# A change to a kernel

A Trainium2 kernel in Tile for eight cores. Each change is traced through the code before it is run; then its result is given, and at the end why.

## The inputs

From the reference program:

~~~python
kernel_name = 'mk_flamingo_gated_d1_seqx_r2_573eb0'
~~~

The reference program's inputs, by name, type and shape, before any split over the cores:

~~~text
x: bfloat16 [16, 512, 1024]
ctx_2048: bfloat16 [16, 512, 1024]
g_xattn: bfloat16 [1]
g_ffn: bfloat16 [1]
L0_xattn_ssm_kernel: bfloat16 [64, 1024]
L0_xattn_D: bfloat16 [64]
L0_ffn_gate_w: bfloat16 [1024, 7]
L0_ffn_expert_bias: bfloat16 [7]
L0_ffn_shared_w1: bfloat16 [1, 1024, 1024]
L0_ffn_shared_w2: bfloat16 [1, 512, 1024]
L0_ffn_routed_w1: bfloat16 [7, 1024, 1024]
L0_ffn_routed_w2: bfloat16 [7, 512, 1024]
~~~

## The kernel

This version passes the check below.

~~~python
import concourse.bass as bass
import concourse.tile as tile
from concourse import mybir
from concourse.kernels.custom_comms.mesh import tile_mesh_allgather_device
F32 = mybir.dt.float32
BF = mybir.dt.bfloat16
F16 = mybir.dt.float16
U16 = mybir.dt.uint16
I32 = mybir.dt.int32
OP = mybir.AluOpType
AF = mybir.ActivationFunctionType
AX = mybir.AxisListType
ALL = ("core_a", "core_b", "hbm")
GROUPS = [list(range(8))]
E = 7
CAP = 8192 // E
C = 192
ZROW = E * 1024
def input_shard_spec():
    return {
        "x": (None, ALL, None),
        "ctx_2048": (None, ALL, None),
        "L0_xattn_ssm_kernel": (ALL, None),
        "L0_xattn_D": (ALL,),
    }
def vw(t, off, dims):
    b = t[:]
    return bass.AP(b.tensor, b.offset + off, [list(b.ap[0])] + [list(d) for d in dims])
def kernel(tc, ins, outs):
    nc = tc.nc
    x, ctx = ins["x"], ins["ctx_2048"]
    out = outs[0]
    V, S, G, PE = nc.vector, nc.scalar, nc.gpsimd, nc.tensor
    kpad = nc.dram_tensor("kpad", [8, 1152], F16, kind="Internal")
    xgd = nc.dram_tensor("xgd", [ZROW, 1024], BF, kind="Internal")
    ydram = nc.dram_tensor("ydram", [ZROW + 1, 1024], BF, kind="Internal")
    mine = nc.dram_tensor("mine", [1024 * 1024], BF, kind="Internal")
    every = nc.dram_tensor("every", [8 * 1024 * 1024], BF, kind="Internal")
    cst = tc.alloc_tile_pool(name="cst", bufs=1)
    per = tc.alloc_tile_pool(name="per", bufs=1)
    idb = cst.tile([128, 128], BF, name="idb")
    idf = cst.tile([128, 128], F32, name="idf")
    onef = cst.tile([128, 128], F32, name="onef")
    V.memset(onef[:], 1.0)
    G.affine_select(idf[:], onef[:], [[-1, 128]], OP.is_equal, 0.0, base=0, channel_multiplier=1)
    V.tensor_copy(idb[:], idf[:])
    gx = cst.tile([128, 1], BF, name="gx")
    gf = cst.tile([128, 1], BF, name="gf")
    nc.sync.dma_start(gx[:], ins["g_xattn"][:].partition_broadcast(128))
    nc.sync.dma_start(gf[:], ins["g_ffn"][:].partition_broadcast(128))
    tgx = cst.tile([128, 1], F32, name="tgx")
    tgf = cst.tile([128, 1], F32, name="tgf")
    S.activation(tgx[:], gx[:], AF.Tanh)
    S.activation(tgf[:], gf[:], AF.Tanh)
    gwb = cst.tile([128, 8, E], BF, name="gwb")
    nc.sync.dma_start(gwb[:], ins["L0_ffn_gate_w"][:, :].rearrange("(a p) e -> p a e", p=128))
    gwf = cst.tile([128, 8, E], F32, name="gwf")
    V.tensor_copy(gwf[:], gwb[:])
    ebb = cst.tile([128, E], BF, name="ebb")
    nc.sync.dma_start(ebb[:], ins["L0_ffn_expert_bias"][:].partition_broadcast(128))
    eb = cst.tile([128, E], F32, name="eb")
    V.tensor_copy(eb[:], ebb[:])
    kb = cst.tile([8, 1024], BF, name="kb")
    db = cst.tile([8, 1], BF, name="db")
    nc.sync.dma_start(kb[:], ins["L0_xattn_ssm_kernel"][:, :])
    nc.sync.dma_start(db[:], ins["L0_xattn_D"][:].rearrange("(h o) -> h o", o=1))
    kp = cst.tile([8, 1152], F16, name="kp")
    V.memset(kp[:], 0.0)
    V.tensor_copy(kp[:, 128:1152], kb[:])
    V.tensor_tensor(kp[:, 128:129], kb[:, 0:1], db[:], OP.add)
    nc.sync.dma_start(kpad[:, :], kp[:])
    base = per.tile([128, 8, 1024], BF, name="base")
    xnn = per.tile([128, 8, 1024], BF, name="xnn")
    xnT = per.tile([128, 8, 1024], BF, name="xnT")
    raw = per.tile([128, 8, E], F32, name="raw")
    mean = per.tile([128, 8], F32, name="mean")
    rinv = per.tile([128, 8], F32, name="rinv")
    ws1 = per.tile([128, 8, 1024], BF, name="ws1")
    ws2 = per.tile([128, 4, 1024], BF, name="ws2")
    zb = per.tile([128, 1024], BF, name="zb")
    G.memset(zb[:], 0.0)
    att = tc.alloc_tile_pool(name="att", bufs=2)
    at1 = tc.alloc_tile_pool(name="at1", bufs=1)
    kvp = tc.alloc_tile_pool(name="kvp", bufs=2)
    fgp = tc.alloc_tile_pool(name="fgp", bufs=1)
    sm = tc.alloc_tile_pool(name="sm", bufs=2)
    psA = tc.alloc_tile_pool(name="psA", bufs=4, space=bass.MemoryType.PSUM)
    psB = tc.alloc_tile_pool(name="psB", bufs=2, space=bass.MemoryType.PSUM)
    psT = tc.alloc_tile_pool(name="psT", bufs=2, space=bass.MemoryType.PSUM)
    Fb = [fgp.tile([128, 2 * 768], F32, name=f"Fb{i}") for i in range(2)]
    for f in Fb:
        G.memset(f[:], 0.0)
    st8 = [dict() for _ in range(8)]
    def load(h):
        D = st8[h]
        hs = slice(h * 8, h * 8 + 8)
        D["cn"] = cn = at1.tile([128, 1024], BF, name="cn")
        D["xa"] = xa = at1.tile([128, 1024], BF, name="xa")
        nc.sync.dma_start(cn[:], ctx[:, hs, :])
        nc.sync.dma_start(xa[:], x[:, hs, :])
        D["T"] = T = att.tile([128, 1024], F16, name="T")
        kp_ap = kpad[:, :]
        nc.sync.dma_start(T[:], bass.AP(kp_ap.tensor, kp_ap.offset + h * 1152 + 1, [[1, 128], [1, 1024]]))
    def prep_ln(h):
        D = st8[h]
        D["cr"] = cr = at1.tile([128, 8, 128], BF, name="cr")
        S.copy(cr[:], vw(D["cn"], 127, [[128, 8], [-1, 128]]))
        xa = D["xa"]
        st = sm.tile([128, 2, 6], F32, name="st")
        mv = sm.tile([128, 2], F32, name="mv")
        for i in range(2):
            V.bn_stats(st[:, i, :], xa[:, i * 512:(i + 1) * 512])
        V.bn_aggr(mv[:], st[:])
        ve = sm.tile([128, 1], F32, name="ve")
        V.tensor_single_scalar(ve[:], mv[:, 1:2], 1e-5, OP.add)
        sd = sm.tile([128, 1], F32, name="sd")
        S.activation(sd[:], ve[:], AF.Sqrt)
        rs = sm.tile([128, 1], F32, name="rs")
        V.reciprocal(rs[:], sd[:])
        V.tensor_tensor(rs[:], rs[:], tgx[:], OP.mult)
        nb = sm.tile([128, 1], F32, name="nb")
        V.scalar_tensor_tensor(nb[:], mv[:, 0:1], -1.0, rs[:], OP.mult, OP.mult)
        D["qn"] = qn = at1.tile([128, 1024], F32, name="qn")
        S.activation(qn[:], xa[:], AF.Identity, bias=nb[:], scale=rs[:])
    def prep_k(h):
        D = st8[h]
        D["kT"] = kT = att.tile([128, 8, 128], BF, name="kT")
        pk = psT.tile([128, 8, 128], BF, name="pk", tag="tr")
        for lb in range(8):
            PE.transpose(pk[:, lb, :], D["cr"][:, lb, :], idb[:])
        S.copy(kT[:].rearrange("p a (j b) -> p a j b", b=16), pk[:].rearrange("p a (b j) -> p a j b", b=16))
    def prep_x(h):
        D = st8[h]
        D["xT"] = xT = att.tile([128, 8, 128], BF, name="xT")
        px = psT.tile([128, 8, 128], BF, name="px", tag="tr")
        for lb in range(8):
            PE.transpose(px[:, lb, :], D["xa"][:, lb * 128:(lb + 1) * 128], idb[:])
        S.copy(xT[:].rearrange("p a (j b) -> p a j b", b=16), px[:].rearrange("p a (b j) -> p a j b", b=16))
    def prep_q(h, hf):
        D = st8[h]
        if hf == 0:
            D["q2"] = att.tile([128, 8, 192], F32, name="q2")
        q2 = D["q2"]
        pq = psT.tile([128, 4, 128], F32, name="pq", tag="tr")
        for i in range(4):
            lb = hf * 4 + i
            PE.transpose(pq[:, i, :], D["qn"][:, lb * 128:(lb + 1) * 128], idf[:])
        pv = pq[:].rearrange("p a (b j) -> p a j b", b=16)
        q2v = q2[:, hf * 4:hf * 4 + 4, :].rearrange("p a (j b) -> p a j b", b=16)
        S.copy(q2v[:, :, 0:8, :], pv)
        S.copy(q2v[:, :, 8:12, :], pv[:, :, 0:4, :])
    def prep_s(h):
        D = st8[h]
        kT = D["kT"]
        D["kh"] = kh = at1.tile([128, 8, 192], BF, name="kh")
        D["kl"] = kl = at1.tile([128, 8, 192], BF, name="kl")
        khu, kTu = kh[:].bitcast(U16), kT[:].bitcast(U16)
        V.tensor_single_scalar(khu[:, :, 0:128], kTu, 0xFFE0, OP.bitwise_and)
        V.tensor_single_scalar(khu[:, :, 128:192], kTu[:, :, 0:64], 0xFFE0, OP.bitwise_and)
        V.tensor_tensor(kl[:, :, 0:128], kT[:], kh[:, :, 0:128], OP.subtract)
        V.tensor_tensor(kl[:, :, 128:192], kT[:, :, 0:64], kh[:, :, 0:64], OP.subtract)
        D["kvs"] = [kvp.tile([128, 8, 576], F16, name=nm) for nm in ("kvh", "kvl")]
    def prep_kv(h, hf):
        D = st8[h]
        kT = D["kT"]
        a = hf * 4
        for kv, src in zip(D["kvs"], (D["kh"], D["kl"])):
            V.tensor_tensor(
                vw(kv, a * 576, [[576, 4], [128, 4], [1, 128]]),
                vw(kT, a * 128, [[128, 4], [0, 4], [1, 128]]),
                vw(src, a * 192, [[192, 4], [16, 4], [1, 128]]), OP.mult)
            V.tensor_tensor(kv[:, a:a + 4, 512:576], kT[:, a:a + 4, 0:64], src[:, a:a + 4, 64:128], OP.mult)
    def conv(h, hooks):
        D = st8[h]
        T, kvs, q2, xT = D["T"], D["kvs"], D["q2"], D["xT"]
        D["x1"] = x1 = att.tile([128, 8, 128], F32, name="x1")
        B = psB.tile([128, 8, 64], F32, name="B")
        for lo in range(8):
            A = psA.tile([128, 512], F32, name="A")
            n = 2 * (lo + 1)
            k = 0
            for li in range(lo + 1):
                w = T[:, (lo - li) * 128:(lo - li + 1) * 128]
                for kv in kvs:
                    PE.matmul(A[:], w, kv[:, li, 0:512], start=(k == 0), stop=(k == n - 1))
                    PE.matmul(B[:, lo, :], w, kv[:, li, 512:576], start=(k == 0), stop=(k == n - 1))
                    k += 1
            i = lo % 2
            if i == 0:
                F = Fb[(lo // 2) % 2]
                GH = att.tile([128, 2, 512], F32, name="GH")
            V.tensor_tensor(
                vw(F, i * 768, [[192, 4], [1, 128]]), A[:].rearrange("p (d x) -> p d x", d=4),
                vw(q2, lo * 192, [[0, 4], [1, 128]]), OP.mult)
            V.tensor_tensor(
                GH[:, i, 0:384].rearrange("p (d x) -> p d x", d=3), A[:, 128:512].rearrange("p (d x) -> p d x", d=3),
                vw(q2, lo * 192 + 16, [[16, 3], [1, 128]]), OP.mult)
            if i == 1:
                V.tensor_tensor(
                    vw(GH, 384, [[512, 2], [64, 2], [1, 64]]), vw(B, (lo - 1) * 64, [[64, 2], [0, 2], [1, 64]]),
                    vw(q2, (lo - 1) * 192 + 64, [[192, 2], [64, 2], [1, 64]]), OP.mult)
                F2 = vw(F, 0, [[768, 2], [1, 704]])
                s1 = sm.tile([128, 2, 352], F32, name="s1")
                s2 = sm.tile([128, 2, 256], F32, name="s2")
                G.tensor_tensor(s1[:], F2[:, :, 0:352], F2[:, :, 352:704], OP.add)
                G.tensor_tensor(s2[:], GH[:, :, 0:256], GH[:, :, 256:512], OP.add)
                t1 = sm.tile([128, 2, 176], F32, name="t1")
                G.tensor_tensor(t1[:], s1[:, :, 0:176], s1[:, :, 176:352], OP.add)
                t2 = sm.tile([128, 2, 128], F32, name="t2")
                G.tensor_tensor(t2[:], s2[:, :, 0:128], s2[:, :, 128:256], OP.add)
                G.tensor_tensor(t1[:, :, 0:48], t1[:, :, 0:48], t1[:, :, 128:176], OP.add)
                G.tensor_tensor(t1[:, :, 0:128], t1[:, :, 0:128], t2[:], OP.add)
                D.setdefault("t1s", {})[lo] = t1
            for f in hooks.get(lo, ()):
                f()
    def fin_x1(h, lo):
        D = st8[h]
        t1 = D["t1s"][lo]
        V.tensor_tensor(D["x1"][:, lo - 1:lo + 1, :], t1[:, :, 0:128], D["xT"][:, lo - 1:lo + 1, :], OP.add)
    def post_t(h):
        D = st8[h]
        D["ss"] = ss = sm.tile([128, 4], F32, name="ss")
        for hf in range(2):
            xh = psT.tile([128, 4, 128], F32, name="xh", tag="tr")
            for i in range(4):
                PE.transpose(xh[:, i, :], D["x1"][:, hf * 4 + i, :], idf[:])
            xf = xh[:].rearrange("p a t -> p (a t)")
            sqj = sm.tile([128, 512], BF, name="sqj")
            S.activation(sqj[:], xf, AF.Square, accum_out=ss[:, 2 + hf:3 + hf])
            S.activation(base[:, h, hf * 512:(hf + 1) * 512], xf, AF.Identity, accum_out=ss[:, hf:hf + 1])
    def post_g(h):
        D = st8[h]
        ss = D["ss"]
        pr = psT.tile([128, 8], F32, name="pr", tag="tr")
        for lb in range(8):
            PE.matmul(pr[:, 0:E], D["x1"][:, lb, :], gwf[:, lb, :], start=(lb == 0), stop=(lb == 7))
        m = mean[:, h:h + 1]
        V.tensor_scalar(m, ss[:, 0:1], ss[:, 1:2], 1.0 / 1024, OP.add, OP.mult)
        q = sm.tile([128, 1], F32, name="q")
        V.tensor_scalar(q[:], ss[:, 2:3], ss[:, 3:4], 1.0 / 1024, OP.add, OP.mult)
        m2 = sm.tile([128, 1], F32, name="m2")
        V.tensor_tensor(m2[:], m, m, OP.mult)
        V.tensor_tensor(q[:], q[:], m2[:], OP.subtract)
        V.tensor_scalar(q[:], q[:], 0.0, 1e-5, OP.max, OP.add)
        S.activation(q[:], q[:], AF.Sqrt)
        V.reciprocal(rinv[:, h:h + 1], q[:])
        D["nm"] = nm = sm.tile([128, 1], F32, name="nm")
        V.scalar_tensor_tensor(nm[:], m, -1.0, rinv[:, h:h + 1], OP.mult, OP.mult)
        V.tensor_copy(raw[:, h, :], pr[:, 0:E])
    def post_n(h):
        S.activation(xnn[:, h, :], base[:, h, :], AF.Identity, bias=st8[h]["nm"][:], scale=rinv[:, h:h + 1])
    def post_x(h):
        pn = psT.tile([128, 8, 128], BF, name="pn", tag="tr")
        for lb in range(8):
            PE.transpose(pn[:, lb, :], xnn[:, h, lb * 128:(lb + 1) * 128], idb[:])
        S.copy(xnT[:, :, h * 128:(h + 1) * 128], pn[:])
    load(0)
    prep_ln(0)
    prep_k(0)
    prep_s(0)
    prep_x(0)
    prep_kv(0, 0)
    prep_q(0, 0)
    prep_kv(0, 1)
    prep_q(0, 1)
    load(1)
    nc.sync.dma_start(ws1[:], ins["L0_ffn_shared_w1"][0, :, :].rearrange("(a p) f -> p a f", p=128))
    nc.sync.dma_start(ws2[:], ins["L0_ffn_shared_w2"][0, :, :].rearrange("(a p) f -> p a f", p=128))
    for e in range(E):
        for r in range(8):
            nc.sync.dma_start(xgd[e * 1024 + r * 128:e * 1024 + (r + 1) * 128, :], zb[:])
    nc.sync.dma_start(ydram[ZROW:ZROW + 1, :], zb[0:1, :])
    for h in range(8):
        hk = {i: [] for i in range(8)}
        if h > 0:
            hk[1].append(lambda: fin_x1(h - 1, 7))
            hk[4].append(lambda: post_t(h - 1))
            hk[5].append(lambda: post_g(h - 1))
            hk[6].append(lambda: post_n(h - 1))
            hk[7].append(lambda: post_x(h - 1))
        hk[2].append(lambda: fin_x1(h, 1))
        hk[4].append(lambda: fin_x1(h, 3))
        hk[6].append(lambda: fin_x1(h, 5))
        if h < 7:
            hk[1].insert(0, lambda: prep_ln(h + 1))
            hk[2].append(lambda: prep_k(h + 1))
            hk[3].append(lambda: (prep_s(h + 1), prep_x(h + 1)))
            hk[4].insert(0, lambda: (prep_q(h + 1, 0), prep_kv(h + 1, 0)))
            hk[5].insert(0, lambda: prep_q(h + 1, 1))
            hk[6].append(lambda: prep_kv(h + 1, 1))
        if h < 6:
            hk[5].append(lambda: load(h + 2))
        conv(h, hk)
    fin_x1(7, 7)
    post_t(7)
    post_g(7)
    post_n(7)
    post_x(7)
    for p in (psT, psB, psA, sm, fgp, kvp, at1, att):
        p.release()
    rt = tc.alloc_tile_pool(name="rt", bufs=1)
    psR = tc.alloc_tile_pool(name="psR", bufs=2, space=bass.MemoryType.PSUM)
    pg = psR.tile([128, 8], F32, name="pg", tag="r")
    for lb in range(8):
        PE.matmul(pg[:, 0:E], onef[:], gwf[:, lb, :], start=(lb == 0), stop=(lb == 7))
    gs = rt.tile([128, E], F32, name="gs")
    V.tensor_copy(gs[:], pg[:, 0:E])
    lg = rt.tile([128, 8, E], F32, name="lg")
    tmp = rt.tile([128, 8, E], F32, name="tmp")
    V.tensor_tensor(tmp[:], vw(mean, 0, [[1, 8], [0, E]]), vw(gs, 0, [[0, 8], [1, E]]), OP.mult)
    V.tensor_tensor(lg[:], raw[:, :, 0:E], tmp[:], OP.subtract)
    V.tensor_tensor(lg[:], lg[:], vw(rinv, 0, [[1, 8], [0, E]]), OP.mult)
    V.tensor_tensor(lg[:], lg[:], vw(eb, 0, [[0, 8], [1, E]]), OP.add)
    V.tensor_single_scalar(lg[:], lg[:], -80.0, OP.max)
    aff = rt.tile([128, 8, E], F32, name="aff")
    S.activation(aff[:], lg[:], AF.Exp, scale=-1.0)
    V.tensor_single_scalar(aff[:], aff[:], 1.0, OP.add)
    V.reciprocal(aff[:], aff[:])
    rank = rt.tile([128, 8, E], F32, name="rank")
    G.iota(rank[:], [[0, 8], [-1, E]], base=8, channel_multiplier=0, allow_small_or_imprecise_dtypes=True)
    cur = rt.tile([128, 8, E], F32, name="cur")
    V.tensor_copy(cur[:], aff[:])
    mask = rt.tile([128, 8, E], F32, name="mask")
    oh = rt.tile([128, 8, E], F32, name="oh")
    mx = rt.tile([128, 8], F32, name="mx")
    mxb = vw(mx, 0, [[1, 8], [0, E]])
    for r in range(2):
        V.tensor_reduce(mx[:], cur[:], AX.X, OP.max)
        V.tensor_tensor(oh[:], cur[:], mxb, OP.is_equal)
        V.tensor_tensor(oh[:], oh[:], rank[:], OP.mult)
        V.tensor_reduce(mx[:], oh[:], AX.X, OP.max)
        V.tensor_tensor(oh[:], oh[:], mxb, OP.is_equal)
        if r == 0:
            V.tensor_copy(mask[:], oh[:])
            V.scalar_tensor_tensor(cur[:], oh[:], -4.0, cur[:], OP.mult, OP.add)
        else:
            V.tensor_tensor(mask[:], mask[:], oh[:], OP.add)
    sc = rt.tile([128, 8, 8], F32, name="sc")
    V.memset(sc[:], -1.0)
    V.tensor_tensor(tmp[:], aff[:], mask[:], OP.mult)
    V.scalar_tensor_tensor(sc[:, 0:E, :].rearrange("p e h -> p h e"), mask[:], -1.0, tmp[:], OP.add, OP.add)
    po = psR.tile([64, 128], F32, name="po", tag="r")
    PE.transpose(po[:], sc[:].rearrange("p e h -> p (e h)"), idf[:])
    own = rt.tile([64, 128], F32, name="own")
    V.tensor_copy(own[:], po[:])
    alls = rt.tile([64, 8, 128], F32, name="alls")
    tile_mesh_allgather_device(tc, alls[:], own[:], "R p f -> S p R f", replica_groups=GROUPS)
    blk = rt.tile([64, 64], F32, name="blk")
    low = rt.tile([64, 64], F32, name="low")
    V.memset(blk[:], 1.0)
    G.affine_select(blk[:], blk[:], [[-8, 8], [0, 8]], OP.is_ge, 0.0, base=0, channel_multiplier=1)
    G.affine_select(blk[:], blk[:], [[8, 8], [0, 8]], OP.is_ge, 0.0, base=7, channel_multiplier=-1)
    G.affine_select(low[:], blk[:], [[1, 64]], OP.is_gt, 0.0, base=0, channel_multiplier=-1)
    wp = tc.alloc_tile_pool(name="wp", bufs=1)
    ring = [(ws1, ws2)] + [(wp.tile([128, 8, 1024], BF, name=f"wa{i}"), wp.tile([128, 4, 1024], BF, name=f"wb{i}")) for i in range(2)]
    hp = tc.alloc_tile_pool(name="hp", bufs=2)
    psH = tc.alloc_tile_pool(name="psH", bufs=4, space=bass.MemoryType.PSUM)
    psY = tc.alloc_tile_pool(name="psY", bufs=2, space=bass.MemoryType.PSUM)
    def load_w(e):
        a, b = ring[(e + 1) % 3]
        nc.sync.dma_start(a[:], ins["L0_ffn_routed_w1"][e, :, :].rearrange("(a p) f -> p a f", p=128))
        nc.sync.dma_start(b[:], ins["L0_ffn_routed_w2"][e, :, :].rearrange("(a p) f -> p a f", p=128))
        return a, b
    wts_ = [load_w(0), load_w(1)]
    w1, w2 = ws1, ws2
    for tg in range(2):
        hT = hp.tile([128, 4, 512], BF, name="hT")
        for ft in range(4):
            p1 = psH.tile([128, 512], F32, name="p1", tag="h")
            p2 = psH.tile([128, 512], F32, name="p2", tag="h")
            for p, f in ((p2, ft + 4), (p1, ft)):
                for lb in range(8):
                    PE.matmul(p[:], w1[:, lb, f * 128:(f + 1) * 128], xnT[:, lb, tg * 512:(tg + 1) * 512], start=(lb == 0), stop=(lb == 7))
            sl = hp.tile([128, 512], F32, name="sl")
            S.activation(sl[:], p2[:], AF.Silu)
            V.scalar_tensor_tensor(hT[:, ft, :], p1[:], tgf[:], sl[:], OP.mult, OP.mult)
        for i in range(4):
            h = tg * 4 + i
            for dh in range(2):
                py = psY.tile([128, 512], F32, name="py", tag="y")
                for ft in range(4):
                    PE.matmul(py[:], hT[:, ft, i * 128:(i + 1) * 128], w2[:, ft, dh * 512:(dh + 1) * 512], start=(ft == 0), stop=False)
                PE.matmul(py[:], idb[:], base[:, h, dh * 512:(dh + 1) * 512], start=False, stop=True)
                S.copy(base[:, h, dh * 512:(dh + 1) * 512], py[:])
    allf = alls[:].rearrange("p c f -> p (c f)")
    junk = rt.tile([64, 1024], BF, name="junk")
    cnt = rt.tile([64, 1], F32, name="cnt")
    tt = rt.tile([64, 1], F32, name="tt")
    V.memset(tt[:], 0.5)
    def count(thr):
        V.tensor_scalar(junk[:], allf, thr[:], None, OP.is_ge, OP.add, accum_out=cnt[:])
        pc = psR.tile([64, 1], F32, name="pc", tag="r")
        PE.matmul(pc[:], blk[:], cnt[:], start=True, stop=True)
        return pc
    u = rt.tile([64, 1], F32, name="u")
    for k in range(1, 25):
        pc = count(tt)
        st_ = 2.0 ** -k
        V.tensor_scalar(u[:], pc[:], float(CAP), st_, OP.is_ge, OP.mult)
        V.scalar_tensor_tensor(tt[:], u[:], -st_ + (st_ / 2 if k < 24 else 0.0), tt[:], OP.add, OP.add)
    thi = rt.tile([64, 1], F32, name="thi")
    V.tensor_single_scalar(thi[:], tt[:], 2.0 ** -24, OP.add)
    pc = count(thi)
    need = rt.tile([64, 1], F32, name="need")
    V.tensor_scalar(need[:], pc[:], -1.0, float(CAP), OP.mult, OP.add)
    tie = rt.tile([64, 8, 128], F32, name="tie")
    V.tensor_scalar(tie[:], alls[:], thi[:], None, OP.is_lt)
    V.scalar_tensor_tensor(tie[:], alls[:], tt[:], tie[:], OP.is_ge, OP.mult)
    r1 = rt.tile([64, 16, 8], F32, name="r1")
    V.tensor_reduce(r1[:], tie[:].rearrange("p c (j b) -> p b c j", b=16), AX.X, OP.add)
    r1f = r1[:].rearrange("p b c -> p (b c)")
    pt = psR.tile([64, 128], F32, name="pt", tag="r")
    PE.matmul(pt[:], blk[:], r1f, start=True, stop=True)
    zz = rt.tile([64, 128], F32, name="zz")
    V.memset(zz[:], 0.0)
    r2 = rt.tile([64, 128], F32, name="r2")
    V.tensor_copy(r2[:], pt[:])
    inc = rt.tile([64, 128], F32, name="inc")
    V.tensor_tensor_scan(inc[:], r2[:], zz[:], 0.0, OP.add, OP.add)
    V.tensor_tensor(inc[:], inc[:], r2[:], OP.subtract)
    pl = psR.tile([64, 128], F32, name="pl", tag="r")
    PE.matmul(pl[:], low[:], r1f, start=True, stop=True)
    off = rt.tile([64, 16, 8], F32, name="off")
    V.tensor_tensor(off[:].rearrange("p b c -> p (b c)"), inc[:], pl[:], OP.add)
    pid = nc.vector.partition_id()
    cj = rt.tile([64, 8, 16], F32, name="cj")
    V.tensor_copy(cj[:, 0, :], off[:].rearrange("p b c -> p c b")[:, bass.ds(pid, 1), :])
    sure = rt.tile([64, 128], F32, name="sure")
    tio = rt.tile([64, 8, 16], F32, name="tio")
    tiof = tio[:].rearrange("p j b -> p (j b)")
    V.tensor_scalar(sure[:], own[:], thi[:], None, OP.is_ge)
    V.tensor_scalar(tiof, own[:], tt[:], None, OP.is_ge)
    V.tensor_tensor(tiof, tiof, sure[:], OP.subtract)
    for j in range(1, 8):
        V.tensor_tensor(cj[:, j, :], cj[:, j - 1, :], tio[:, j - 1, :], OP.add)
    kept = rt.tile([64, 128], F32, name="kept")
    V.scalar_tensor_tensor(kept[:], cj[:].rearrange("p j b -> p (j b)"), need[:], tiof, OP.is_lt, OP.mult)
    V.tensor_tensor(kept[:], kept[:], sure[:], OP.add)
    inc2 = rt.tile([64, 128], F32, name="inc2")
    V.tensor_tensor_scan(inc2[:], kept[:], zz[:], 0.0, OP.add, OP.add)
    pf = psR.tile([64, 1], F32, name="pf", tag="r")
    PE.matmul(pf[:], low[:], inc2[:, 127:128], start=True, stop=True)
    offs = rt.tile([64, 1], F32, name="offs")
    V.tensor_copy(offs[:], pf[:])
    pos = rt.tile([64, 128], F32, name="pos")
    V.tensor_scalar(pos[:], inc2[:], offs[:], None, OP.add)
    V.tensor_tensor(pos[:], pos[:], kept[:], OP.mult)
    V.tensor_single_scalar(pos[:], pos[:], -1.0, OP.add)
    pp = psR.tile([128, 64], F32, name="pp", tag="r")
    PE.transpose(pp[:], pos[:], idf[0:64, 0:64])
    posT = rt.tile([128, 8, 8], F32, name="posT")
    V.tensor_copy(posT[:].rearrange("p e h -> p (e h)"), pp[:])
    phys = rt.tile([128, E, 8], F32, name="phys")
    pk_ = posT[:, 0:E, :]
    kp_ = rt.tile([128, E, 8], F32, name="kp_")
    V.tensor_single_scalar(kp_[:], pk_, 0.0, OP.is_ge)
    eo = rt.tile([128, E, 8], F32, name="eo")
    G.iota(eo[:], [[1024, E], [0, 8]], base=-ZROW, channel_multiplier=0, allow_small_or_imprecise_dtypes=True)
    V.tensor_tensor(phys[:], pk_, eo[:], OP.add)
    V.tensor_tensor(phys[:], phys[:], kp_[:], OP.mult)
    pht = phys[:].rearrange("p e h -> p h e")
    rows = rt.tile([128, 2, 8], F32, name="rows")
    wts = rt.tile([128, 2, 8], F32, name="wts")
    ph2 = rt.tile([128, 8, E], F32, name="ph2")
    V.tensor_copy(ph2[:], pht)
    eqw = rt.tile([128, 8, E], F32, name="eqw")
    for r in range(2):
        V.tensor_reduce(rows[:, r, :], ph2[:], AX.X, OP.min)
        V.tensor_tensor(eqw[:], ph2[:], vw(rows, r * 8, [[1, 8], [0, E]]), OP.is_equal)
        V.tensor_tensor(tmp[:], eqw[:], aff[:], OP.mult)
        V.tensor_reduce(wts[:, r, :], tmp[:], AX.X, OP.add)
        if r == 0:
            V.tensor_single_scalar(eqw[:], eqw[:], -1.0, OP.mult)
            V.scalar_tensor_tensor(ph2[:], eqw[:], 1.0, ph2[:], OP.add, OP.mult)
    V.tensor_single_scalar(wts[:], wts[:], tgf[:], OP.mult)
    rowi = rt.tile([128, 2, 8], I32, name="rowi")
    V.tensor_single_scalar(rowi[:], rows[:], float(ZROW), OP.add)
    for h in range(8):
        for r in range(2):
            G.indirect_dma_start(
                xgd[:, :], bass.IndirectOffsetOnAxis(ap=rowi[:, r, h:h + 1], axis=0), xnn[:, h, :], None,
                bounds_check=ZROW - 1, oob_is_err=False)
    for e in range(E):
        if e + 2 < E:
            wts_.append(load_w(e + 2))
        w1, w2 = wts_[e]
        xr0 = hp.tile([128, 1024], BF, name="xr0")
        xr1 = hp.tile([C - 128, 1024], BF, name="xr1")
        nc.sync.dma_start(xr0[:], xgd[e * 1024:e * 1024 + 128, :])
        nc.sync.dma_start(xr1[:], xgd[e * 1024 + 128:e * 1024 + C, :])
        xg = hp.tile([128, 8, C], BF, name="xg")
        for hf in range(2):
            pt_ = psR.tile([128, 4, C], BF, name="pt_", tag="r")
            for i in range(4):
                lb = hf * 4 + i
                PE.transpose(pt_[:, i, 0:128], xr0[:, lb * 128:(lb + 1) * 128], idb[:])
                PE.transpose(pt_[:, i, 128:C], xr1[:, lb * 128:(lb + 1) * 128], idb[0:C - 128, 0:C - 128])
            V.tensor_copy(xg[:, hf * 4:hf * 4 + 4, :], pt_[:])
        hr = hp.tile([128, 4, C], BF, name="hr")
        for ft in range(4):
            p1 = psH.tile([128, C], F32, name="p1r", tag="h")
            p2 = psH.tile([128, C], F32, name="p2r", tag="h")
            for p, f in ((p2, ft + 4), (p1, ft)):
                for lb in range(8):
                    PE.matmul(p[:], w1[:, lb, f * 128:(f + 1) * 128], xg[:, lb, :], start=(lb == 0), stop=(lb == 7))
            sl = hp.tile([128, C], F32, name="slr")
            S.activation(sl[:], p2[:], AF.Silu)
            V.tensor_tensor(hr[:, ft, :], p1[:], sl[:], OP.mult)
        for s0, sn in ((0, 128), (128, C - 128)):
            yr = hp.tile([128, 1024], BF, name="yr")
            for dh in range(2):
                py = psY.tile([128, 512], F32, name="pyr", tag="y")
                for ft in range(4):
                    PE.matmul(py[0:sn, :], hr[:, ft, s0:s0 + sn], w2[:, ft, dh * 512:(dh + 1) * 512], start=(ft == 0), stop=(ft == 3))
                S.copy(yr[0:sn, dh * 512:(dh + 1) * 512], py[0:sn, :])
            nc.sync.dma_start(ydram[e * 1024 + s0:e * 1024 + s0 + sn, :], yr[0:sn, :])
    fin = tc.alloc_tile_pool(name="fin", bufs=3)
    mv2 = mine[:].rearrange("(h p d) -> h p d", h=8, p=128)
    for h in range(8):
        ys = []
        for r in range(2):
            y = fin.tile([128, 1024], BF, name=f"y{r}")
            G.indirect_dma_start(y[:], None, ydram[:, :], bass.IndirectOffsetOnAxis(ap=rowi[:, r, h:h + 1], axis=0))
            ys.append(y)
        o = fin.tile([128, 1024], BF, name="o")
        V.scalar_tensor_tensor(o[:], ys[0][:], wts[:, 0, h:h + 1], base[:, h, :], OP.mult, OP.add)
        V.scalar_tensor_tensor(o[:], ys[1][:], wts[:, 1, h:h + 1], o[:], OP.mult, OP.add)
        nc.sync.dma_start(mv2[h, :, :], o[:])
    tile_mesh_allgather_device(tc, every[:], mine[:], None, replica_groups=GROUPS)
    ev = every[:].rearrange("(c h j b d) -> c h j b d", c=8, h=8, j=8, b=16)
    ov = out.rearrange("b (c h j) d -> c h j b d", c=8, h=8)
    for c in range(8):
        for h in range(8):
            (nc.sync if h % 2 else nc.scalar).dma_start(ov[c, h, :, :, :], ev[c, h, :, :, :])
    for p in (fin, psY, psH, hp, wp, psR, rt, per, cst):
        p.release()
~~~

## The check

Each version is built for the chip and then run in the instruction-level simulator with its race detector on. The run must end, and the outputs must be finite and agree with the reference within bounds. A version can fail by a data race, a semaphore race, a deadlock, NaN or inf, wrong values, a read of memory that it has not written, or a refusal by the build. The simulator fills memory that was never written with NaN and refuses most reads of bytes that still belong to an earlier tile. Tile gives a tile its slot at its first write; tiles of one tag take their slots in the order in which the code first writes them, while other ready work may be reordered; a deadlock over slots is found when the kernel is built. The race detector takes semaphore waits and drains, with what follows from them, as order. Queue order serves between TensorE's matmuls and transposes, except in the row-tile case below; on another engine it does not order a compute instruction's write after an earlier compute instruction's read, whatever the distance. It also counts as data races, when nothing orders them, two engines on one PSUM bank and 32-partition quadrant, reads included; two matmuls from different row tiles of one tiling mode into one bank and quadrant; and two Pool instructions in which different Q7 cores both read or both write the same 16 partitions, the cores being counted from each operand's start partition. A wait on an engine's compute instruction covers its earlier compute instructions. Most reads of SBUF or PSUM bytes last written under another tensor's name are refused, padding included.

## Change 1, to the kernel above

~~~diff
--- before.py
+++ after.py
@@ -1,6 +1,8 @@
 import concourse.bass as bass
 import concourse.tile as tile
 from concourse import mybir
+from concourse.kernels.custom_comms.operand import get_peer_info
+from concourse.libnrt import ArmIdentity
 from concourse.kernels.custom_comms.mesh import tile_mesh_allgather_device
 F32 = mybir.dt.float32
 BF = mybir.dt.bfloat16
@@ -23,6 +25,9 @@
         "L0_xattn_ssm_kernel": (ALL, None),
         "L0_xattn_D": (ALL,),
     }
+CORE = {a.logical: a.pa for a in (ArmIdentity(k, n=128) for k in range(128))}
+def route(src, dst):
+    return get_peer_info(CORE[src], CORE[dst])
 def vw(t, off, dims):
     b = t[:]
     return bass.AP(b.tensor, b.offset + off, [list(b.ap[0])] + [list(d) for d in dims])
@@ -30,12 +35,11 @@
     nc = tc.nc
     x, ctx = ins["x"], ins["ctx_2048"]
     out = outs[0]
+    pid = nc.partition_id()
     V, S, G, PE = nc.vector, nc.scalar, nc.gpsimd, nc.tensor
     kpad = nc.dram_tensor("kpad", [8, 1152], F16, kind="Internal")
     xgd = nc.dram_tensor("xgd", [ZROW, 1024], BF, kind="Internal")
     ydram = nc.dram_tensor("ydram", [ZROW + 1, 1024], BF, kind="Internal")
-    mine = nc.dram_tensor("mine", [1024 * 1024], BF, kind="Internal")
-    every = nc.dram_tensor("every", [8 * 1024 * 1024], BF, kind="Internal")
     cst = tc.alloc_tile_pool(name="cst", bufs=1)
     per = tc.alloc_tile_pool(name="per", bufs=1)
     idb = cst.tile([128, 128], BF, name="idb")
@@ -422,7 +426,6 @@
     PE.matmul(pl[:], low[:], r1f, start=True, stop=True)
     off = rt.tile([64, 16, 8], F32, name="off")
     V.tensor_tensor(off[:].rearrange("p b c -> p (b c)"), inc[:], pl[:], OP.add)
-    pid = nc.vector.partition_id()
     cj = rt.tile([64, 8, 16], F32, name="cj")
     V.tensor_copy(cj[:, 0, :], off[:].rearrange("p b c -> p c b")[:, bass.ds(pid, 1), :])
     sure = rt.tile([64, 128], F32, name="sure")
@@ -514,23 +517,39 @@
                     PE.matmul(py[0:sn, :], hr[:, ft, s0:s0 + sn], w2[:, ft, dh * 512:(dh + 1) * 512], start=(ft == 0), stop=(ft == 3))
                 S.copy(yr[0:sn, dh * 512:(dh + 1) * 512], py[0:sn, :])
             nc.sync.dma_start(ydram[e * 1024 + s0:e * 1024 + s0 + sn, :], yr[0:sn, :])
+    for p in (psY, psH, hp, wp):
+        p.release()
     fin = tc.alloc_tile_pool(name="fin", bufs=3)
-    mv2 = mine[:].rearrange("(h p d) -> h p d", h=8, p=128)
-    for h in range(8):
-        ys = []
-        for r in range(2):
-            y = fin.tile([128, 1024], BF, name=f"y{r}")
-            G.indirect_dma_start(y[:], None, ydram[:, :], bass.IndirectOffsetOnAxis(ap=rowi[:, r, h:h + 1], axis=0))
-            ys.append(y)
-        o = fin.tile([128, 1024], BF, name="o")
-        V.scalar_tensor_tensor(o[:], ys[0][:], wts[:, 0, h:h + 1], base[:, h, :], OP.mult, OP.add)
-        V.scalar_tensor_tensor(o[:], ys[1][:], wts[:, 1, h:h + 1], o[:], OP.mult, OP.add)
-        nc.sync.dma_start(mv2[h, :, :], o[:])
-    tile_mesh_allgather_device(tc, every[:], mine[:], None, replica_groups=GROUPS)
-    ev = every[:].rearrange("(c h j b d) -> c h j b d", c=8, h=8, j=8, b=16)
+    ldp = tc.alloc_tile_pool(name="ldp", bufs=1)
+    land = ldp.tile([128, 7, 8, 1024], BF, name="land")
     ov = out.rearrange("b (c h j) d -> c h j b d", c=8, h=8)
-    for c in range(8):
-        for h in range(8):
-            (nc.sync if h % 2 else nc.scalar).dma_start(ov[c, h, :, :, :], ev[c, h, :, :, :])
-    for p in (fin, psY, psH, hp, wp, psR, rt, per, cst):
+    NG = 4
+    with tc.collective(replica_groups=GROUPS, shared_outs=[land[:]], sems=NG) as cc:
+        for g in range(NG):
+            hs = list(range(g * 8 // NG, (g + 1) * 8 // NG))
+            for h in hs:
+                ys = []
+                for r in range(2):
+                    y = fin.tile([128, 1024], BF, name=f"y{r}")
+                    G.indirect_dma_start(y[:], None, ydram[:, :], bass.IndirectOffsetOnAxis(ap=rowi[:, r, h:h + 1], axis=0))
+                    ys.append(y)
+                V.scalar_tensor_tensor(base[:, h, :], ys[0][:], wts[:, 0, h:h + 1], base[:, h, :], OP.mult, OP.add)
+                V.scalar_tensor_tensor(base[:, h, :], ys[1][:], wts[:, 1, h:h + 1], base[:, h, :], OP.mult, OP.add)
+            for arm in tc.SwitchCoreId([mybir.EngineType.Pool], n=128):
+                rank = arm.logical % 8
+                if rank == 0:
+                    inc = 0
+                    for r in range(1, 8):
+                        inc += bin(route(arm.logical + r, arm.logical).peer_dma_mask).count("1")
+                    cc.wait_inc(cc.sems[g], inc, acquire=[land[:]])
+                else:
+                    to = route(arm.logical, arm.logical - rank)
+                    cc.remote_dma(
+                        land[:, rank - 1, hs[0]:hs[-1] + 1, :], base[:, hs[0]:hs[-1] + 1, :], remote_sem=cc.sems[g],
+                        pid=to.peer_pid, routing_id=to.peer_routing_id, dma_engine_mask=to.peer_dma_mask)
+            with tc.If(pid == 0):
+                for h in hs:
+                    for c in range(8):
+                        (nc.sync if c % 2 else nc.scalar).dma_start(ov[c, h, :, :, :], land[:, c - 1, h, :] if c else base[:, h, :])
+    for p in (ldp, fin, psR, rt, per, cst):
         p.release()
~~~

### Trace

1. The diff, in order.
- Imports `get_peer_info` and `ArmIdentity`. Adds `CORE` and `route`.
- `pid = nc.partition_id()` moves to the top and is no longer Vector-only. The later `nc.vector.partition_id()` goes.
- DRAM tensors `mine` and `every` go.
- `psY, psH, hp, wp` are released before `fin` is allocated.
- `fin` keeps tags `y0`, `y1` at bufs=3 and loses `o`.
- New pool `ldp`, bufs=1, with `land` [128,7,8,1024] BF.
- The second allgather becomes a `tc.collective` with 4 semaphores, `remote_dma` into core 0's `land`, and writes accumulated in place in `base`.
- Output DMAs run only under `tc.If(pid == 0)`, from `land` and `base`.
- Final releases are `ldp, fin, psR, rt, per, cst`.

2. Pool order. At `fin` the live pools are cst, per, rt, psR, wp, hp, psH, psY. The release order psY, psH, hp, wp is the reverse of the allocation order, with psR below. Then fin and ldp are pushed and later popped as ldp, fin, psR, rt, per, cst. The stack order holds.

3. Moved `pid`. The reader is `off[...][:, bass.ds(pid, 1), :]` in a Vector copy, and `tc.If(pid == 0)` needs the value on the DMA-issuing engines. An id taken for all engines serves both as far as the printed lines show. Its body is not printed.

4. Name reuse. Inside the arms `rank = arm.logical % 8` and `inc = 0` rebind Python names that held tiles. The last use of tile `inc` is the add into `off`, and the last use of tile `rank` is in the top-2 loop. Both precede the rebinding. Closed.

5. Does `land` fit? Its row is 7 * 8 * 1024 * 2 = 114,688 bytes per partition. What stays live beside it is added in bytes, with small tiles padded to 32.
- cst: idb 256, idf 512, onef 512; gx, gf, tgx, tgf 128; gwb 128, gwf 224; ebb, eb 64; kb 2048, db 32, kp 2304. Sum 6,208.
- per: base, xnn, xnT 3 * 16,384 = 49,152; raw 224, mean 32, rinv 32; ws1 16,384, ws2 8,192; zb 2,048. Sum 76,064.
- rt, first part: gs 32; lg, tmp, aff, rank, cur, mask, oh 7 * 224 = 1,568; mx 32; sc 256; own 512; alls 4,096; blk and low 512; junk 2,048; cnt, tt, u, thi, need 160; tie 4,096. Subtotal 13,312.
- rt, second part: r1, zz, r2, inc, off, cj, sure, tio, kept, inc2 10 * 512 = 5,120; offs 32; pos 512; posT 256; phys, kp_, eo 672; rows, wts 128; ph2, eqw 448; rowi 64. Subtotal 7,232. Sum of rt 20,544.
- fin: 2 tags * 3 * 2,048 = 12,288.
- ldp: 114,688.
Total 6,208 + 76,064 + 20,544 + 12,288 + 114,688 = 229,792.

6. The limit. The Trainium skill's SBUF page gives 224 KiB = 229,376 active bytes per partition on trn2, and about 208 KiB = 212,992 usable once the 16 KiB descriptor scratch is set aside. The total is about 16,800 bytes over the usable size, and 416 over the physical size. Could padding explain the excess? Without it the small tiles save about 28 bytes each over some dozen tiles, near 360 in all. That leaves the total still above even 229,376, and far above 212,992. The scratch is in use here, since `G.indirect_dma_start` is a Pool-queue DMA.

7. Does the same count accept the earlier version? There the last phase held cst + per + rt = 102,816. wp added 2 * (16,384 + 8,192) = 49,152. hp per slot is hT 4,096, sl 2,048, xr0 2,048, xr1 2,048, xg 3,072, hr 1,536, slr 768, yr 2,048 = 17,664, doubled 35,328. fin with `o` was 18,432. Sum 205,728, which is under 212,992. The method agrees with a kernel that builds.

8. Could anything below `land` be free by then? The diff releases only wp and hp, 84,480 bytes in SBUF. `ws1`, `ws2`, `xnT` and `zb` (43,008 bytes together) are dead by then but belong to `per`, released after the collective. `tie`, `alls` and `junk` sit in `rt`, also released at the end. Each belongs to a pool that is still unreleased, so none lends its slot to `ldp`. Nothing closes the shortfall.

9. Does `land` have to be given a slot on every core? One program is built, the tile is named in `shared_outs` and read under `tc.If`, so it is allocated whatever the rank is.

10. The remaining data flow. For g=0, hs = [0,1]; for g=2, [4,5]; for g=3, [6,7]. Rank r writes `land[:, r-1, 2g:2g+2, :]`, so ranks 1..7 fill slots 0..6 with disjoint bytes. Core 0 reads `land[:, c-1, h, :]` for c = 1..7 and `base` for c = 0. Partition p = 16j + b matches `ov`'s (j, b), and the element count is 128 * 1024 on both sides. Indexing is consistent.

11. Semaphores. Group g has its own `cc.sems[g]`. The wait value sums the set bits of seven masks, one increment per engine used if that is how `remote_dma` counts. Its body is not printed, so this stays unjudged. `acquire=[land[:]]` is meant to order the DMA reads after the wait.

12. In-place `base` is written elementwise over the same addresses with two tensor inputs, so no half-split mode applies. `remote_dma` for g reads rows 2g and 2g+1, and later groups write other rows. No conflict.

13. Weighing. Indices, names and pool order hold. The space total does not: 229,792 bytes per partition against about 208 KiB usable, on every schedule, since it is a matter of allocation. It is met at build, before any semaphore or value question. The forecast is that the build will refuse the kernel for lack of SBUF when `land` is placed.

Verdict before the run: the build refuses it (chance of passing: 4 in 100).

### Result

The version was refused by the build.

~~~text
ValueError: Not enough space for pool "ldp" with 112 kb per partition, max_allocated=0 in MemoryType.SB. There was 95.4375 kb per partition left
Pool allocated at kernel.py:584
~~~

## Trying a fix

Step 6 of the trace found this fault: `ldp` asks for 112 kb, 114,688 bytes, where 95.4375 kb, 97,728 bytes, remain, so 16,960 are missing. Step 8 names `ws1` and `ws2`, 24,576 dead bytes held by `per`; placed in `wp`, they go before `land` is allocated.

~~~diff
--- before.py
+++ after.py
@@ -80,6 +80,4 @@
     mean = per.tile([128, 8], F32, name="mean")
     rinv = per.tile([128, 8], F32, name="rinv")
-    ws1 = per.tile([128, 8, 1024], BF, name="ws1")
-    ws2 = per.tile([128, 4, 1024], BF, name="ws2")
     zb = per.tile([128, 1024], BF, name="zb")
     G.memset(zb[:], 0.0)
@@ -269,6 +267,4 @@
     prep_q(0, 1)
     load(1)
-    nc.sync.dma_start(ws1[:], ins["L0_ffn_shared_w1"][0, :, :].rearrange("(a p) f -> p a f", p=128))
-    nc.sync.dma_start(ws2[:], ins["L0_ffn_shared_w2"][0, :, :].rearrange("(a p) f -> p a f", p=128))
     for e in range(E):
         for r in range(8):
@@ -357,4 +353,8 @@
     G.affine_select(low[:], blk[:], [[1, 64]], OP.is_gt, 0.0, base=0, channel_multiplier=-1)
     wp = tc.alloc_tile_pool(name="wp", bufs=1)
+    ws1 = wp.tile([128, 8, 1024], BF, name="ws1")
+    ws2 = wp.tile([128, 4, 1024], BF, name="ws2")
+    nc.sync.dma_start(ws1[:], ins["L0_ffn_shared_w1"][0, :, :].rearrange("(a p) f -> p a f", p=128))
+    nc.sync.dma_start(ws2[:], ins["L0_ffn_shared_w2"][0, :, :].rearrange("(a p) f -> p a f", p=128))
     ring = [(ws1, ws2)] + [(wp.tile([128, 8, 1024], BF, name=f"wa{i}"), wp.tile([128, 4, 1024], BF, name=f"wb{i}")) for i in range(2)]
     hp = tc.alloc_tile_pool(name="hp", bufs=2)
~~~

Releasing `wp` now returns 24,576 bytes more, so 122,304 are left for the 114,688 of `land`. The expert phase keeps its total, since the same two tiles only change pool, and the attention phase needs less. The shared weights are loaded before `load_w(0)` and still read before ring slot 0 is refilled. What the refusal may have hidden is the collective: the mask count, the acquire across arms, and output written on core 0 only. Chance of passing: 77 in 100.

The patched version was refused by the build.

~~~text
ValueError: After the barrier signal I-4640 (kernel.py:527), a core can reach the end of the program without waiting for the barrier (by arm 4 of any switch_core_id). On that path, issue one of the tc.collective's transfers or signals, or call its wait_entry_barrier.
~~~

### A second try, on top of the first

The first fault is gone: `ldp` was placed, and a second fault that it hid shows. The message sets the barrier signal at kernel.py:527, the line `with tc.collective(...)`, and finds a path to the end of the program without a wait for that barrier. In each of the four groups an arm with `rank` other than 0 issues `cc.remote_dma`, a transfer. The `rank == 0` arm holds only `cc.wait_inc`, which by default executes nothing and so is neither transfer nor signal. The reported arm 4 is likely such a receiver, its index being mapped by `arm.logical`. The change set this off by making core 0 a pure receiver. The receiver's path needs a barrier wait once; its own arm in group 0 is the place, with `land` as the buffer it synchronizes.

~~~diff
--- before.py
+++ after.py
@@ -539,4 +539,6 @@
                 rank = arm.logical % 8
                 if rank == 0:
+                    if g == 0:
+                        cc.wait_entry_barrier(synchronizes=[land[:]])
                     inc = 0
                     for r in range(1, 8):
~~~

Every path now meets the entry barrier in group 0: seven ranks of each eight by a transfer, the receiver by the explicit call. No cycle arises, as the signal belongs to the opening of the collective and precedes these arms. The call's body is not printed; that `synchronizes` takes a list of buffers, as `acquire` does, is likely but open. The mask count, the output path under `tc.If` and the shared landing tile are still untested by a run. Chance of passing: 62 in 100.

The patched version passed the check.

The patched version passed, so both build refusals are cured; no line was run on a chip. The run does not test the two patches apart in the simulator. With `ws1` and `ws2` in `wp`, their loads wait for the last use of the attention tiles on the same bytes. That arm 4 is a receiver, and that `synchronizes` takes `[land[:]]`, were guesses at left-out lines; the run bears out both.

## Why change 1 failed

The rule for space is that a pool counts in full until it is released, whether or not its tiles are still read. It follows from the sum of the printed shapes, which meets the build's figure within 160 bytes that the printed lines do not explain; the usable size is from the Trainium skill's SBUF page. Before the change the last phase needed 205,728 bytes, since the gathered result went to the DRAM tensor `every` and no landing tile stood in SBUF.

The second fault has its own rule, stated by the build: no core may reach the end of the program, by its arms of the core switches, without waiting for the entry barrier, by one of the collective's transfers or signals or by `wait_entry_barrier`. `cc.wait_inc` is a declaration and by default executes nothing, so it does not serve. Before the change no explicit barrier was in the kernel's own lines, as `tile_mesh_allgather_device` carried both exchanges.

On a chip. The build refuses this version, so no program exists and nothing reaches a chip.

The trace in hindsight. The forecast was right, by the true cause. Steps 5 and 6 decided it, within 160 bytes of the build's own shortfall. Step 7 tested the method on the passing kernel, and step 8 showed that nothing below `land` had been freed. Step 8 left `xnn` off its list of dead tiles; with it they come to 59,392 bytes.

The trace missed the second refusal. Step 11 looked at counts and `acquire`, and no step asked how core 0, which sends nothing, waits for the entry barrier. The space fault hid that until the first patch. Steps 3 and 11 rested on bodies not printed; the patched version passed with both the moved `pid` and the mask count unchanged.

To carry over. When a change adds a large landing tile late in a kernel, add up in bytes every pool still unreleased at that point, dead tiles included, and compare the sum with the roughly 208 KiB usable per partition. Test the same sum on the passing version first. Then follow each core's path through the collective: one that only receives still has to wait for the entry barrier.
